# A change to a kernel

A Trainium2 kernel in raw Bass for eight cores. Each change is traced through the code before it is run; then its result is given, and at the end why.

## The inputs

From the reference program:

~~~python
kernel_name = 'mk_sandwich_d1_jaxref_1024_8fa582'
~~~

The reference program's inputs, by name, type and shape, before any split over the cores:

~~~text
L0_attn_x: float32 [8, 4096, 1024]
L0_ffn_slot_init: float32 [64, 1024]
L0_ffn_w1: float32 [2048, 512]
L0_ffn_b1: float32 [512]
L0_ffn_w2: float32 [512, 64]
L0_ffn_b2: float32 [64]
L0_ffn_tau: float32 [1]
L0_ffn_Wih: float32 [3072, 1024]
L0_ffn_Whh: float32 [3072, 1024]
L0_ffn_bih: float32 [3072]
L0_ffn_bhh: float32 [3072]
L0_ffn_wq: float32 [1024, 256]
L0_ffn_bq: float32 [256]
L0_ffn_wk: float32 [1024, 256]
L0_ffn_bk: float32 [256]
L0_ffn_wv: float32 [1024, 1024]
L0_ffn_bv: float32 [1024]
L0_ffn_ln_g: float32 [1024]
L0_ffn_ln_b: float32 [1024]
L0_ffn_wvp: float32 [1024, 1024]
L0_ffn_bvp: float32 [1024]
L0_ffn_wo: float32 [1024, 1024]
L0_ffn_bo: float32 [1024]
~~~

## The kernel

This version passes the check below. Parts that the changes do not touch are left out, as marked.

~~~python
import numpy as np
import ml_dtypes
import concourse.bass as bass
import concourse.mybir as mybir
from concourse.bass_utils import run_bass_kernel_spmd
from contextlib import ExitStack
F32 = mybir.dt.float32
BF16 = mybir.dt.bfloat16
AF = mybir.ActivationFunctionType
OP = mybir.AluOpType
AX = mybir.AxisListType.X
P = 128
NT = 32
NP = NT // 2
D = 1024
H = 512
NS = 64
DQ = 256
EPS = 1e-5
ROOT_EPS = EPS ** 0.5
NCORES = 8
NX1 = 5
GROUPS = (0, 1, 2, 3, 4, 6, 8, 10, 12, 16, 20, 24, 28, NT)
NX3 = 8
GC = 4
NW = 3
NSP = 4
NMID = 3
NCHUNK = 52
NG = NCHUNK // GC
ROWS = ("bhr", "bhz", "bhn", "bir", "biz", "bin", "bv", "g", "b", "bo")
NROW = 2 * len(ROWS)
SELECT = {"r": ("bhr", "bir"), "z": ("bhz", "biz"), "hn": ("bhn",), "in": ("bin",), "bv": ("bv",),
          "g": ("g",), "b": ("b",), "bo0": 0, "bo1": 1}
NSEL = len(SELECT)
def _build():
    nc = bass.Bass("TRN2", target_bir_lowering=False, dynamic_dma_scratch_size=4096)
    def din(name, shp, dt=F32):
        return nc.dram_tensor(name, shp, dt, kind="ExternalInput").ap()
    x_d = din("x", [NP, P, 2 * D])
    out_d = nc.dram_tensor("out", [NT * P, D], F32, kind="ExternalOutput").ap()
# ... lines 42 to 51 left out
    x2_d = nc.dram_tensor("x2", [NSP, P, 2 * D], F32, kind="Internal").ap()
# ... lines 53 to 59 left out
    def row(ap, n, parts):
        return ap.rearrange("(o j) -> o j", o=1).broadcast_to((parts, n))
    es = ExitStack()
    with es:
        sbt = lambda name, shp, dt=F32: es.enter_context(nc.sbuf_tensor(name, shp, dt))
        sem = lambda name: es.enter_context(nc.semaphore(name))
# ... lines 66 to 92 left out
        bn6 = sbt("bn6", [P, 24])
        bqk = sbt("bqk_s", [P, 12])
        wsl = sbt("wsl", [P, NW * GC * D], BF16)
        x1b = sbt("x1b", [P, NX1 * D], BF16)
        tri, upr, one, eye = (cmat[:, k * P:(k + 1) * P] for k in range(4))
        R0 = es.enter_context(nc.psum_tensor("R0", [P, D], F32))
        R1 = es.enter_context(nc.psum_tensor("R1", [P, D], F32))
        R2 = es.enter_context(nc.psum_tensor("R2", [P, D], F32))
        R3 = es.enter_context(nc.psum_tensor("R3", [P, D], F32))
        RR = [R0, R1, R2, R3]
        SI = R2[:, 0:H]
        XB = R2[:, H:D].bitcast(BF16)
        BA = R3[:, 0:H]
        BB = R3[:, H:D]
        SPARE = R0[:, H:D]
        DN = R1[:, 0:1]
        ea = ExitStack()
        sba = lambda name, shp, dt=F32: ea.enter_context(nc.sbuf_tensor(name, shp, dt))
# ... lines 111 to 127 left out
        sbm = lambda name, shp, dt=F32: em.enter_context(nc.sbuf_tensor(name, shp, dt))
        msl = sbm("msl", [P, NMID * GC * D], BF16)
        spk = x1b[:, 4 * D:5 * D].bitcast(F32)
        c_ps = sbm("cps", [P, P])
        aT = sbm("aT", [P, NP * P], BF16)
        siT = sbm("siT", [P, H], BF16)
        svd = sbm("svd", [P, D], BF16)
        snb = svd[:, 0:H]
        snT = svd[:, H:D]
        vb = siT
        svT = x1b[:, 4 * D:5 * D]
        svf = wsl[:, 8 * D:10 * D].bitcast(F32)
        qd = sbm("qd", [P, 2 * P], BF16)
        kTs = sbm("kTs", [P, 2 * NS], BF16)
        ebd = sbm("ebd", [P, P], BF16)
        ebT = sbm("ebT", [P, P], BF16)
        sm = sbm("smx", [P, 16])
        st3 = sbm("st3", [P, 4])
        em.close()
        pr = gh[:, 0:H]
        pz = gh[:, H:D]
        hn = gh[:, D:D + H]
        yv = pr
        def xs(j):
            return sb_x[:, j * D:(j + 1) * D]
        def x1s(j):
            return x1b[:, (j % NX1) * D:(j % NX1 + 1) * D]
        def x3s(j):
            return x3b[:, (j % NX3) * D:(j % NX3 + 1) * D]
        def pair(p):
            return sb_x[:, 2 * p * D:2 * (p + 1) * D]
        def slot(g):
            if NW <= g < NW + NSP:
                return pair(g - NW).bitcast(BF16)
            ten, k = ((wsl, g) if g < NW else (x1b, 0) if g == 7 else (msl, g - 8) if g < 11 else (wsl, g - 11))
            return ten[:, k * GC * D:(k + 1) * GC * D]
        def wch(c):
            return slot(c // GC)[:, (c % GC) * D:(c % GC + 1) * D]
# ... lines 166 to 171 left out
        s_rows = [sem(f"rows{k}") for k in range(2)]
        (s_st, s_w1a, s_w1b, s_w2, s_cmat, s_e2, s_tau, s_b1, s_b2, s_sel, s_bqk, s_spk, s_ps, s_out) = (
            sem(f"d_{n}") for n in ("st", "w1a", "w1b", "w2", "cmat", "e2", "tau", "b1", "b2", "sel", "bqk",
                                    "spk", "ps", "out"))
        s_set, s_r1, s_s2, s_r3, s_x3 = (sem(n) for n in ("set", "r1", "s2", "r3", "x3"))
        s_x1 = [sem("x1even"), sem("x1odd")]
# ... lines 178 to 182 left out
        s_sqc, s_sqx, s_gA, s_gB, s_exp, s_gh = (
            sem(n) for n in ("sqc", "sqx", "gA", "gB", "exp", "gh"))
        (s_dn, s_siT0, s_pr, s_pz, s_pn, s_alT, s_snT0, s_qk, s_sc, s_pv, s_ebT0, s_sco, s_gb, s_psm, s_yT0, s_pvp, s_po) = (sem("m_" + n) for n in ("dn", "siT0", "pr", "pz", "pn", "alT", "snT0", "qk", "sc", "pv", "ebT0", "sco",
                                          "gb", "psm", "yT0", "pvp", "po"))
        (s_siT, s_ebd0, s_gates, s_snT, s_qk1, s_soft, s_norm, s_yT, s_svT, s_mean, s_svd0) = (
            sem("m_" + n) for n in ("siT", "ebd0", "gates", "snT", "qk1", "soft", "norm", "yT", "svT", "mean", "svd0"))
        (s_tr_r, s_tr_z, s_tr_n, s_aT, s_eb, s_vb, s_msq, s_svf, s_svd1, s_yrs) = (
            sem("m_" + n) for n in ("tanh_r", "tanh_z", "tanh_n", "aT", "eb", "vb", "msq", "svf", "svd1",
                                    "yrs"))
        s_tp, s_tq, s_tv, s_ts, s_tf = (sem("t_" + n) for n in ("prod", "sqr", "var", "scale", "sum"))
        def group(j):
            return max(k for k, a in enumerate(GROUPS) if a <= j)
        def xin(j):
            return s_xin[j if j < 2 else j - j % 2]
        NQ = NT // 4
        LOAD_AT = {2: (2,), 4: (0, 1, 3), 5: (4, 5, 6), 7: (7,)}
        GATE_AT = {4: 0, 6: 1, 8: 2}
        turns = list(range(2 * NSP, NT)) + list(range(2 * NSP))
        def a_bank(i):
            return {NP - 3: R0[:, 0:H], NP - 2: R0[:, H:D], NP - 1: R1[:, H:D]}.get(i, BA)
        def b_bank(i):
            return R1[:, 0:H] if i == NP - 2 else BB
        def LG(i):
            return R0[:, 0:2 * NS] if i == NP - 1 else BA[:, 0:2 * NS]
        def by4(ap):
            return ap.rearrange("p (t s) -> p t s", s=NS)
        def sp_program(s):
            def load_x(a, n):
                o = a % 2 * D
                s.dma_start(out=sb_x[:, a * D:(a + n) * D], in_=x_d[a // 2, :, o:o + n * D]).then_inc(s_xin[a], 16)
# ... lines 213 to 215 left out
            load_x(4, 2)
            load_x(6, 2)
            s.wait_ge(s_w1a, 16)
            for a in range(8, 24, 2):
                load_x(a, 2)
            def spill(p):
                s.wait_ge(s_x2, 2 * p + 2)
                s.dma_start(out=x2_d[p], in_=pair(p)).then_inc(s_spill[p], 16)
            for g in range(2):
                s.wait_ge(s_gate, g + 1)
                load_x(24 + 4 * g, 2)
                load_x(26 + 4 * g, 2)
            for p in range(NSP):
                spill(p)
            s.dma_start(out=bqk[:], in_=bqk_d).then_inc(s_bqk, 16)
            s.wait_ge(s_cum, NT)
            s.dma_start(out=spk, in_=spk_d).then_inc(s_spk, 16)
            s.wait_ge(s_al, NP // 2)
            s.wait_ge(s_si, NT)
            s.wait_ge(s_sqx, NT)
            s.dma_start(out=c_ps[:], in_=cps_d).then_inc(s_ps, 16)
            for p in range(NSP):
                s.wait_ge(s_spill[p], 16)
                if p == 0:
                    s.wait_ge(s_pz, 2)
                elif p < 3:
                    s.wait_ge(s_pn, p)
                else:
                    s.wait_ge(s_qk, 1)
                s.wait_ge(s_wm[12], 16)
                s.dma_start(out=pair(p), in_=x2_d[p]).then_inc(s_back[p], 16)
            for u, j in enumerate(turns):
                s.wait_ge(s_tf, u + 1)
                s.dma_start(out=out_r[:, j, :], in_=xs(j)).then_inc(s_out, 16)
            s.wait_ge(s_out, 16 * NT)
        def pool_program(g):
            def load(name_sem, out, in_):
                g.dma_start(out=out, in_=in_).then_inc(name_sem, 16)
            def load_group(name_sem, out, in_):
                load(name_sem, out.rearrange("p (k c) -> p k c", c=2 * D), in_.rearrange("k p c -> p k c"))
            def load_whh(n):
                for u in range(2):
                    load_group(s_whh[n][u], whh_at[n][:, u * GC * D:(u + 1) * GC * D], whh_d[n, u])
            def stats_pow(k):
                a, b = GROUPS[k], GROUPS[k + 1]
                g.wait_ge(s_var, k + 1)
                g.tensor_tensor(r1[:, a:b], r1[:, a:b], half[:, 0:b - a], op=OP.pow).then_inc(s_r1, 1)
            def make_x1(j):
                if not 0 <= j < NT:
                    return
                if j in GROUPS:
                    g.wait_ge(s_r1, group(j) + 1)
                if j >= NX1:
                    g.wait_ge(s_cum, j - NX1 + 3)
                g.tensor_scalar(x1s(j), xs(j), nm[:, j:j + 1], r1[:, j:j + 1],
                                op0=OP.add, op1=OP.mult).then_inc(s_x1[j % 2], 1)
            def scale2(j):
                if not 0 <= j < NT:
                    return
                g.wait_ge(s_sqc, j + 1)
                g.tensor_tensor(s2[:, j:j + 1], s2[:, j:j + 1], half[:, 0:1], op=OP.pow).then_inc(s_s2, 1)
            def root3(j):
                if not 0 <= j < NT:
                    return
                g.wait_ge(s_sqx, j + 1)
                g.tensor_tensor(r3[:, j:j + 1], r3[:, j:j + 1], half[:, 0:1], op=OP.pow).then_inc(s_r3, 1)
            def make_x3(j):
                if not 0 <= j < NT:
                    return
                g.wait_ge(s_r3, j + 1)
                if j == 4:
                    g.wait_ge(s_c0, 1)
                if j >= NX3:
                    g.wait_ge(s_si, j - NX3 + 1)
                g.tensor_scalar(x3s(j), xs(j), nm[:, j:j + 1], r3[:, j:j + 1],
                                op0=OP.add, op1=OP.mult).then_inc(s_x3, 1)
            load(s_st, sT[:], st_d)
            g.memset(rowf, 0.0).then_inc(s_set, 1)
# ... lines 294 to 398 left out
            g.wait_ge(s_norm, 6)
            g.tensor_tensor(sm[:, 10:11], sm[:, 9:10], half[:, 0:1], op=OP.pow).then_inc(s_yrs, 1)
            for u, j in enumerate(turns):
                g.wait_ge(s_tq, u + 1)
                g.tensor_scalar(s2[:, j:j + 1], sq[:, j:j + 1], EPS, 1.0, op0=OP.add, op1=OP.mult).then_inc(s_tv, 1)
                g.wait_ge(s_tv, u + 1)
                g.tensor_tensor(s2[:, j:j + 1], s2[:, j:j + 1], half[:, 0:1], op=OP.pow).then_inc(s_ts, 1)
        def dve_program(v):
            def halves(j):
                if not 0 <= j < NT:
                    return
                b = bn6[:, (j % 2) * 12:(j % 2) * 12 + 12]
                v.wait_ge(xin(j), 16)
                v.bn_stats(b[:, 0:6], sb_x[:, j * D:j * D + H])
                v.bn_stats(b[:, 6:12], sb_x[:, j * D + H:(j + 1) * D]).then_inc(s_bn, 1)
            def moments(j):
                if not 0 <= j < NT:
                    return
                v.wait_ge(s_bn, j + 1)
                v.bn_aggr(mv[:, 2 * j:2 * j + 2], bn6[:, (j % 2) * 12:(j % 2) * 12 + 12]).then_inc(s_agg, 1)
            def scales(k):
                a, b = GROUPS[k], GROUPS[k + 1]
                mvp = mv[:, 2 * a:2 * b].rearrange("p (t k) -> p t k", k=2)
                v.wait_ge(s_agg, b)
                v.tensor_scalar(r1[:, a:b], mvp[:, :, 1], EPS, None, op0=OP.add)
                v.tensor_scalar(nm[:, a:b], mvp[:, :, 0], -1.0, None, op0=OP.mult).then_inc(s_var, 1)
                v.tensor_scalar(nb[:, a:b], mvp[:, :, 0], -1.0 / 32.0, ROOT_EPS / 32.0,
                                op0=OP.mult, op1=OP.add).then_inc(s_nb, 1)
            def make_x2(j):
                if not 0 <= j < NT:
                    return
                v.wait_ge(s_s2, j + 1)
                v.scalar_tensor_tensor(xs(j), RR[j % 2][:], s2[:, j:j + 1], xs(j),
                                       op0=OP.mult, op1=OP.add).then_inc(s_x2, 1)
            def evac_t(j):
                if not 0 <= j < NT:
                    return
                v.wait_ge(s_tr, j + 1)
                v.tensor_copy(xTv[:, j // 2 % 2, :, j % 2, :],
                              XB.rearrange("p (c k) -> p c k", k=P)).then_inc(s_xT, 1)
            def top(i):
                if not 0 <= i < NP:
                    return
                lg = LG(i)
                v.wait_ge(s_lg, i + 1)
                if i == 0:
                    v.wait_ge(s_b2, 16)
                v.tensor_tensor(by4(lg), by4(lg), b2b[:].unsqueeze(1).broadcast_to((P, 2, NS)),
                                op=OP.add).then_inc(s_log, 1)
            def top8(i):
                if not 0 <= i < NP:
                    return
                v.wait_ge(s_log, i + 1)
                for t2 in range(2):
                    v.max(out=m8[:, 8 * t2:8 * t2 + 8], in_=LG(i)[:, t2 * NS:(t2 + 1) * NS]).then_inc(s_top, 1)
            def lower(i):
                if not 0 <= i < NP:
                    return
                for t2 in range(2):
                    o = (2 * (i % 2) + t2) * NS
                    v.wait_ge(s_top, 2 * i + t2 + 1)
                    v.tensor_scalar(db[:, o:o + NS], LG(i)[:, t2 * NS:(t2 + 1) * NS],
                                    m8[:, 8 * t2 + 7:8 * t2 + 8], -1e30, op0=OP.is_lt, op1=OP.mult).then_inc(s_low, 1)
            def distance(i):
                if not 0 <= i < NP:
                    return
                for t2 in range(2):
                    o = (2 * (i % 2) + t2) * NS
                    v.wait_ge(s_low, 2 * i + t2 + 1)
                    v.scalar_tensor_tensor(db[:, o:o + NS], LG(i)[:, t2 * NS:(t2 + 1) * NS],
                                           m8[:, 8 * t2:8 * t2 + 1], db[:, o:o + NS],
                                           op0=OP.subtract, op1=OP.add).then_inc(s_dist, 1)
            def weigh_sum(i):
                if 0 <= i < NP and i % 2:
                    v.wait_ge(s_exp, i // 2 + 1)
                    v.tensor_reduce(zb[:], by4(eb[:]), axis=AX, op=OP.add).then_inc(s_wgt, 1)
            def weigh_over(i):
                if 0 <= i < NP and i % 2:
                    v.wait_ge(s_wgt, 2 * (i // 2) + 1)
                    v.reciprocal(rz[:], zb[:]).then_inc(s_wgt, 1)
            def weigh(i):
                if 0 <= i < NP and i % 2:
                    k = i // 2
                    v.wait_ge(s_wgt, 2 * k + 2)
                    v.tensor_tensor(by4(alpha[:, 4 * k * NS:4 * (k + 1) * NS]), by4(eb[:]),
                                    rz[:].unsqueeze(2).broadcast_to((P, 4, NS)), op=OP.mult).then_inc(s_al, 1)
            def slot_mean():
                v.wait_ge(s_st, 16)
                v.tensor_reduce(smf[:], by4(sT[:]), axis=AX, op=OP.add).then_inc(s_smT, 1)
                v.wait_ge(s_smT, 1)
                v.tensor_scalar(smT[:], smf[:], 1.0 / NS, None, op0=OP.mult).then_inc(s_smT, 1)
            def bias_rows():
                v.wait_ge(s_set, 3)
                v.wait_ge(s_rows[0], 16)
                v.wait_ge(s_rows[1], 16)
                v.tensor_copy(brow[0:32, :], rowf[0:32, :]).then_inc(s_brow, 1)
                v.tensor_copy(rowh, rowf[32:64, :]).then_inc(s_bhi, 1)
                v.wait_ge(s_bhi, 1)
                v.tensor_tensor(brow[32:64, :], rowf[32:64, :], rowh, op=OP.subtract).then_inc(s_brow, 1)
            def tau_row():
                v.wait_ge(s_tau, 16)
                v.tensor_reduce(tmp[:, 0:1], tau[:], axis=AX, op=OP.max,
                                apply_absolute_value=True).then_inc(s_itau, 1)
                v.wait_ge(s_itau, 1)
                v.tensor_scalar(tmp[:, 1:2], tmp[:, 0:1], 0.1, None, op0=OP.add).then_inc(s_itau, 1)
                v.wait_ge(s_itau, 2)
                v.reciprocal(itau[:], tmp[:, 1:2]).then_inc(s_itau, 1)
            def hidden_bias():
                v.wait_ge(s_c0, 1)
                v.wait_ge(s_b1, 16)
                v.tensor_tensor(hbias[:], SI[:, 0:4], b1c[:], op=OP.add).then_inc(s_hbias, 1)
# ... lines 510 to 635 left out
                distance(i)
            weigh_sum(NP - 1)
            weigh_over(NP - 1)
            weigh(NP - 1)
            v.wait_ge(s_dn, 2)
            v.tensor_scalar(dnr, DN, 1e-8, None, op0=OP.add).then_inc(s_siT, 1)
            v.wait_ge(s_siT, 1)
            v.reciprocal(dnr, dnr).then_inc(s_siT, 1)
            v.wait_ge(s_siT, 2)
            v.wait_ge(s_si, NT)
            v.wait_ge(s_sqx, NT)
            v.tensor_scalar(snb, SI, dnr, None, op0=OP.mult).then_inc(s_siT, 1)
            def turned(dst):
                xv = XB[:, 0:4 * P].rearrange("p (k h s) -> p k h s", h=2, s=NS)
                return dst.rearrange("p (h k s) -> p k h s", h=2, k=4), xv
            v.memset(ebd[:], 0.0).then_inc(s_ebd0, 1)
            v.memset(st3[:, 3:4], EPS).then_inc(s_ebd0, 1)
            v.wait_ge(s_siT0, 1)
            v.tensor_copy(*turned(siT[:])).then_inc(s_siT, 1)
            v.wait_ge(s_pr, 2)
            v.wait_ge(s_gh, 3)
            v.tensor_tensor(pr, BA, pr, op=OP.add).then_inc(s_gates, 1)
            v.wait_ge(s_tr_r, 1)
            v.scalar_tensor_tensor(hn, pr, 1.0, hn, op0=OP.add, op1=OP.mult).then_inc(s_gates, 1)
            v.wait_ge(s_pz, 2)
            v.tensor_tensor(pz, BB, pz, op=OP.add).then_inc(s_gates, 1)
            v.wait_ge(s_pn, 2)
            v.wait_ge(s_gates, 2)
            v.scalar_tensor_tensor(hn, hn, 0.5, R0[:, 0:H], op0=OP.mult, op1=OP.add).then_inc(s_gates, 1)
            v.wait_ge(s_tr_z, 1)
            v.tensor_scalar(pr, pz, -0.5, 0.5, op0=OP.mult, op1=OP.add).then_inc(s_gates, 1)
            v.wait_ge(s_spk, 16)
            v.scalar_tensor_tensor(spk, pz, 1.0, spk, op0=OP.add, op1=OP.mult).then_inc(s_gates, 1)
            v.wait_ge(s_tr_n, 1)
            v.wait_ge(s_gates, 5)
            v.tensor_tensor(hn, hn, pr, op=OP.mult).then_inc(s_gates, 1)
            v.wait_ge(s_gates, 7)
            v.scalar_tensor_tensor(snb, spk, 0.5, hn, op0=OP.mult, op1=OP.add).then_inc(s_gates, 1)
            v.wait_ge(s_gates, 8)
            v.scalar_tensor_tensor(hn, spk, 0.5, hn, op0=OP.mult, op1=OP.add).then_inc(s_gates, 1)
            v.wait_ge(s_snT0, 1)
            v.tensor_copy(*turned(snT)).then_inc(s_snT, 1)
            v.wait_ge(s_qk, 1)
            v.wait_ge(s_bqk, 16)
            for k in range(2):
                v.tensor_scalar(qd[:, k * P:(k + 1) * P].rearrange("p (u s) -> p u s", s=NS),
                                R0[:, k * NS:(k + 1) * NS].unsqueeze(1).broadcast_to((P, 2, NS)), bqk[:, k:k + 1],
                                1.0 / 16.0, op0=OP.add, op1=OP.mult).then_inc(s_qk1, 1)
                v.tensor_scalar(kTs[:, k * NS:(k + 1) * NS], R0[:, (2 + k) * NS:(3 + k) * NS], bqk[:, 2 + k:3 + k],
                                None, op0=OP.add).then_inc(s_qk1, 1)
            v.wait_ge(s_sc, 1)
            v.tensor_reduce(sm[:, 0:1], R1[:, H:H + NS], axis=AX, op=OP.max).then_inc(s_soft, 1)
            v.wait_ge(s_soft, 1)
            v.tensor_scalar(sm[:, 1:2], sm[:, 0:1], -1.0, None, op0=OP.mult).then_inc(s_soft, 1)
            v.wait_ge(s_eb, 2)
            v.reciprocal(sm[:, 3:4], sm[:, 2:3]).then_inc(s_soft, 1)
            v.wait_ge(s_ebT0, 1)
            v.tensor_copy(ebT[:], XB[:, 0:P]).then_inc(s_soft, 1)
            v.wait_ge(s_sco, 1)
            v.wait_ge(s_soft, 3)
            v.wait_ge(s_gates, 9)
            v.scalar_tensor_tensor(yv, BB, sm[:, 3:4], hn, op0=OP.mult, op1=OP.add).then_inc(s_norm, 1)
            v.wait_ge(s_norm, 1)
            v.bn_stats(bn6[:, 0:6], yv).then_inc(s_norm, 1)
            v.wait_ge(s_norm, 2)
            v.bn_aggr(st3[:, 0:2], bn6[:, 0:6]).then_inc(s_norm, 1)
            v.wait_ge(s_norm, 3)
            v.tensor_tensor(st3[:, 2:3], st3[:, 0:1], st3[:, 0:1], op=OP.mult).then_inc(s_norm, 1)
            v.wait_ge(s_psm, 1)
            v.tensor_scalar(sm[:, 7:8], R1[:, H:H + 1], -1.0, None, op0=OP.mult).then_inc(s_norm, 1)
            v.wait_ge(s_norm, 5)
            v.wait_ge(s_msq, 1)
            v.scalar_tensor_tensor(sm[:, 9:10], R1[:, H:H + 1], sm[:, 7:8], sm[:, 8:9],
                                   op0=OP.mult, op1=OP.add).then_inc(s_norm, 1)
            v.wait_ge(s_gb, 2)
            v.scalar_tensor_tensor(yv, yv, sm[:, 7:8], SI, op0=OP.add, op1=OP.mult).then_inc(s_norm, 1)
            v.wait_ge(s_norm, 7)
            v.wait_ge(s_yrs, 1)
            v.scalar_tensor_tensor(snb, yv, sm[:, 10:11], R1[:, 0:H], op0=OP.mult, op1=OP.add).then_inc(s_norm, 1)
            v.wait_ge(s_yT0, 1)
            v.tensor_copy(*turned(siT[:])).then_inc(s_yT, 1)
            for m in range(2):
                v.wait_ge(s_pvp, m + 1)
                v.tensor_tensor(svT[:, m * GC * P:(m + 1) * GC * P].rearrange("p (k u s) -> p k u s", u=2, s=NS),
                                (BA, BB)[m][:, 0:GC * NS].rearrange("p (k s) -> p k s", s=NS)
                                .unsqueeze(2).broadcast_to((P, GC, 2, NS)),
                                bqk[:, 4 + m * GC:4 + (m + 1) * GC].unsqueeze(2).unsqueeze(3)
                                .broadcast_to((P, GC, 2, NS)), op=OP.add).then_inc(s_svT, 1)
            v.wait_ge(s_svf, 2)
            v.tensor_scalar(sm[:, 13:14], sm[:, 11:12], sm[:, 12:13], -1.0 / D,
                            op0=OP.add, op1=OP.mult).then_inc(s_mean, 1)
            v.wait_ge(s_mean, 1)
            v.tensor_scalar(svd[:, 0:H], svf[:, 0:H], sm[:, 13:14], None, op0=OP.add).then_inc(s_svd0, 1)
            for u, j in enumerate(turns):
                v.wait_ge(s_ts, u + 1)
                if j < 2 * NSP and j % 2 == 0:
                    v.wait_ge(s_back[j // 2], 16)
                v.scalar_tensor_tensor(xs(j), RR[u % 4][:], s2[:, j:j + 1], xs(j),
                                       op0=OP.mult, op1=OP.add).then_inc(s_tf, 1)
        def act_program(a):
            def load(name_sem, out, in_):
                a.dma_start(out=out, in_=in_).then_inc(name_sem, 16)
            def sq_c(j):
                if not 0 <= j < NT:
                    return
                if j == 0:
                    a.wait_ge(s_e2, 16)
                else:
                    a.wait_ge(s_sqc, j)
                a.wait_ge(s_cum, j + 1)
                a.activation(junk[:, 0:D], RR[j % 2][:], AF.Square, scale=1.0 / 32.0, bias=c_e2[:, j:j + 1],
                             accum_out=sq[:, j:j + 1]).then_inc(s_sqc, 1)
            def sq_x(j):
                if not 0 <= j < NT:
                    return
                a.wait_ge(s_x2, j + 1)
                if j in GROUPS:
                    a.wait_ge(s_nb, group(j) + 1)
                if j:
                    a.wait_ge(s_sqx, j)
                a.activation(junk[:, D:2 * D], xs(j), AF.Square, scale=1.0 / 32.0, bias=nb[:, j:j + 1],
                             accum_out=vr[:, j:j + 1]).then_inc(s_sqx, 1)
            def gelu(bank, jc):
                for q in range(2):
                    t = a.activation(htb[:, (jc + q) * 2 * P:(jc + q + 1) * 2 * P], bank[:, q * 2 * P:(q + 1) * 2 * P],
                                     AF.Gelu, bias=hbias[:, jc + q:jc + q + 1])
                return t
            def gelu_a(i):
                if 0 <= i < NP:
                    a.wait_ge(s_hA, i + 1)
                    if i == 0:
                        a.wait_ge(s_hbias, 1)
                    gelu(a_bank(i), 0).then_inc(s_gA, 1)
            def gelu_b(i):
                if 0 <= i < NP:
                    a.wait_ge(s_hB, i + 1)
                    if i == NP - 1:
                        a.wait_ge(s_lg, NP - 1)
                    gelu(b_bank(i), 2).then_inc(s_gB, 1)
            def exps(k):
                if k == 0:
                    a.wait_ge(s_itau, 3)
                a.wait_ge(s_dist, 4 * k + 4)
                a.activation(eb[:], db[:], AF.Exp, scale=itau[:]).then_inc(s_exp, 1)
            def keep_gate(g):
                a.wait_ge(s_gate, g + 1)
                a.activation(gh[:, g * H:(g + 1) * H], BB, AF.Identity).then_inc(s_gh, 1)
            a.preload_act_table(AF.Gelu)
            load(s_cmat, cmat[:], cmat_d)
# ... lines 785 to 837 left out
                a.preload_act_table(AF.Gelu)
                gelu_b(2 * q + 2)
                gelu_a(2 * q + 2)
                sq_x(4 * q + 9)
                sq_c(4 * q + 11)
                sq_x(4 * q + 10)
                sq_c(4 * q + 12)
            gelu_b(NP - 3)
            sq_x(NT - 1)
            gelu_a(NP - 3)
            a.preload_act_table(AF.Exp)
            exps(NQ - 2)
            a.preload_act_table(AF.Gelu)
            gelu_b(NP - 2)
            gelu_a(NP - 2)
            gelu_b(NP - 1)
            gelu_a(NP - 1)
            a.preload_act_table(AF.Exp)
            exps(NQ - 1)
            a.wait_ge(s_al, NP // 2)
            a.preload_act_table(AF.Exp)
            a.wait_ge(s_gates, 1)
            a.activation(pr, pr, AF.Tanh, scale=0.5).then_inc(s_tr_r, 1)
            a.wait_ge(s_gates, 3)
            a.activation(pz, pz, AF.Tanh, scale=0.5).then_inc(s_tr_z, 1)
            a.wait_ge(s_gates, 4)
            a.activation(hn, hn, AF.Tanh).then_inc(s_tr_n, 1)
            def keep_alpha_t(q):
                a.wait_ge(s_alT, q + 1)
                a.activation(aT[:, 4 * q * P:4 * (q + 1) * P], SPARE.bitcast(BF16)[:, 0:4 * P],
                             AF.Identity).then_inc(s_aT, 1)
            keep_alpha_t(0)
            keep_alpha_t(1)
            keep_alpha_t(2)
            a.wait_ge(s_soft, 2)
            for h in range(2):
                a.activation(ebd[h * NS:(h + 1) * NS, h * NS:(h + 1) * NS], R1[h * NS:(h + 1) * NS, H:H + NS], AF.Exp,
                             bias=sm[h * NS:(h + 1) * NS, 1:2],
                             accum_out=sm[h * NS:(h + 1) * NS, 2:3]).then_inc(s_eb, 1)
            a.wait_ge(s_pv, 2)
            a.activation(vb[:], BA, AF.Identity).then_inc(s_vb, 1)
            keep_alpha_t(3)
            a.wait_ge(s_psm, 2)
            a.activation(sm[:, 8:9], BA[:, 0:1], AF.Identity).then_inc(s_msq, 1)
            for h in range(2):
                a.wait_ge(s_po, h + 1)
                a.activation(svf[:, h * H:(h + 1) * H], R0[:, h * H:(h + 1) * H], AF.Identity,
                             accum_out=sm[:, 11 + h:12 + h]).then_inc(s_svf, 1)
            a.wait_ge(s_mean, 1)
            a.activation(svd[:, H:D], svf[:, H:D], AF.Identity, bias=sm[:, 13:14]).then_inc(s_svd1, 1)
            for u, j in enumerate(turns):
                a.wait_ge(s_tp, u + 1)
                if u:
                    a.wait_ge(s_tq, u)
                a.activation(svT, RR[u % 4][:], AF.Square, scale=1.0 / 32.0,
                             accum_out=sq[:, j:j + 1]).then_inc(s_tq, 1)
        def pe_program(e):
            def cumsum(j):
                if not 0 <= j < NT:
                    return
                R = RR[j % 2]
                if j >= 2:
                    e.wait_ge(s_x2, j - 1)
                    for h in range(2):
                        e.matmul(R[:, h * H:(h + 1) * H], upr, x1s(j - 2)[:, h * H:(h + 1) * H],
                                 start=False, stop=False, skip_group_check=True)
                if j >= 1:
                    for h in range(2):
                        e.matmul(R[:, h * H:(h + 1) * H], one, x1s(j - 1)[:, h * H:(h + 1) * H],
                                 start=(j == 1), stop=False, skip_group_check=True)
                else:
                    e.wait_ge(s_cmat, 16)
                e.wait_ge(s_x1[j % 2], j // 2 + 1)
                e.matmul(R[:, 0:H], tri, x1s(j)[:, 0:H], start=(j == 0), stop=True, skip_group_check=True)
                e.matmul(R[:, H:D], tri, x1s(j)[:, H:D], start=(j == 0), stop=True,
                         skip_group_check=True).then_inc(s_cum, 1)
            def trans(j):
                if not 0 <= j < NT:
                    return
                e.wait_ge(s_x3, j + 1)
                if j:
                    e.wait_ge(s_xT, j)
                for dc in range(8):
                    t = e.transpose(XB[:, dc * P:(dc + 1) * P], x3s(j)[:, dc * P:(dc + 1) * P], eye)
                t.then_inc(s_tr, 1)
            def hidden(i, bank, jcs):
                for q, jc in enumerate(jcs):
                    ob = bank[:, q * 2 * P:(q + 1) * 2 * P]
                    for dc in range(8):
                        t = e.matmul(ob, w1a[:, dc * H + jc * P:dc * H + (jc + 1) * P],
                                     xT[:, (8 * (i % 2) + dc) * 2 * P:(8 * (i % 2) + dc + 1) * 2 * P],
                                     start=(q == 0 and dc == 0), stop=(dc == 7), skip_group_check=True)
                return t
            def hidden_a(i):
# ... lines 932 to 943 left out
            def hidden_b(i):
                if not 0 <= i < NP:
                    return
                e.wait_ge(s_xT, 2 * i + 2)
                if i in GATE_AT:
                    e.wait_ge(s_gh, GATE_AT[i] + 1)
                if i == NP - 2:
                    e.wait_ge(s_x2, NT)
                elif i == NP - 1:
                    e.wait_ge(s_gB, NP - 2)
                hidden(i, b_bank(i), (2, 3)).then_inc(s_hB, 1)
            def logits(i):
# ... lines 956 to 963 left out
                for t2 in range(2):
                    for jc in range(4):
                        t = e.matmul(LG(i)[:, t2 * NS:(t2 + 1) * NS],
                                     htb[:, jc * 2 * P + t2 * P:jc * 2 * P + (t2 + 1) * P],
                                     w2[:, jc * NS:(jc + 1) * NS], start=(t2 == 0 and jc == 0), stop=(jc == 3),
                                     skip_group_check=True)
                t.then_inc(s_lg, 1)
            def slot_in(j):
                if not 0 <= j < NT:
                    return
                if j % 4 == 0:
                    e.wait_ge(s_al, j // 4 + 1)
                for h in range(2):
                    t = e.matmul(SI[h * NS:(h + 1) * NS, :], alpha[:, j * NS:(j + 1) * NS],
                                 x3s(j)[:, h * H:(h + 1) * H], start=(j == 0), stop=(j == NT - 1),
                                 skip_group_check=True)
                t.then_inc(s_si, 1)
            def add_rows(out, what, first=True):
                k = list(SELECT).index(what)
                return e.matmul(out, csel[:, k * P:(k + 1) * P], brow[:], start=first, stop=False,
                                skip_group_check=True)
            def gate_h(g):
                if g == 0:
                    e.wait_ge(s_sel, 16)
                    e.wait_ge(s_brow, 2)
                add_rows(BB, ("r", "z", "hn")[g])
                for dc in range(8):
                    if dc % GC == 0:
                        e.wait_ge(s_whh[g][dc // GC], 16)
                    for h in range(2):
                        t = e.matmul(BB[h * NS:(h + 1) * NS, :], sT[:, dc * NS:(dc + 1) * NS],
                                     whh_at[g][:, dc * D + h * H:dc * D + (h + 1) * H], start=False, stop=(dc == 7),
                                     skip_group_check=True)
                t.then_inc(s_gate, 1)
            def const_sum():
                e.wait_ge(s_w1b, 16)
                e.wait_ge(s_smT, 2)
                for jc in range(4):
                    for dc in range(8):
                        t = e.matmul(SI[:, jc:jc + 1], w1b[:, dc * H + jc * P:dc * H + (jc + 1) * P], smT[:, dc:dc + 1],
                                     start=(jc == 0 and dc == 0), stop=(dc == 7), skip_group_check=True)
                t.then_inc(s_c0, 1)
            def busy(n, bank):
                for _ in range(n):
                    e.matmul(bank, one, cmat[:], start=True, stop=True, skip_group_check=True)
            def weight_sum(tiles):
                for j in tiles:
                    for h in range(2):
                        t = e.matmul(DN[h * NS:(h + 1) * NS, :], alpha[:, j * NS:(j + 1) * NS], one[:, 0:1],
                                     start=(j == 0), stop=(j == NT - 1), skip_group_check=True)
                t.then_inc(s_dn, 1)
            cumsum(0)
# ... lines 1016 to 1090 left out
            busy(3, SPARE)
            def proj(bank, lhs, c0, done, a=0, b=8, first=False):
                for dc in range(a, b):
                    if dc % GC == 0:
                        e.wait_ge(s_wm[(c0 + dc) // GC], 16)
                    for h in range(2):
                        t = e.matmul(bank[h * NS:(h + 1) * NS, :], lhs[:, dc * NS:(dc + 1) * NS],
                                     wch(c0 + dc)[:, h * H:(h + 1) * H], start=(first and dc == 0),
                                     stop=(dc == 7), skip_group_check=True)
                    if dc % GC == GC - 1:
                        t.then_inc(done, 1)
            def alpha_t(q):
                if q:
                    e.wait_ge(s_aT, q)
                for k in range(4):
                    t = e.transpose(SPARE.bitcast(BF16)[:, k * P:(k + 1) * P],
                                    alpha[:, (4 * q + k) * P:(4 * q + k + 1) * P], eye)
                t.then_inc(s_alT, 1)
            def turn(src, done):
                for k in range(4):
                    t = e.transpose(XB[:, k * P:(k + 1) * P], src[:, k * P:(k + 1) * P], eye)
                t.then_inc(done, 1)
            add_rows(R0[:, 0:H], "in")
            e.wait_ge(s_siT, 3)
            turn(snb, s_siT0)
            e.wait_ge(s_siT, 4)
            proj(BA, siT, 0, s_pr, first=True)
            proj(BB, siT, 8, s_pz, first=True)
            proj(R0[:, 0:H], siT, 16, s_pn)
            alpha_t(0)
            e.wait_ge(s_gates, 3)
            busy(2, BB)
            alpha_t(1)
            add_rows(BA, "bv")
            e.wait_ge(s_gates, 8)
            turn(snb, s_snT0)
            e.wait_ge(s_snT, 1)
            e.wait_ge(s_wm[6], 16)
            for m in range(4):
                for dc in range(8):
                    o = (dc % 2) * H + m * P
                    t = e.matmul(R0[:, m * NS:(m + 1) * NS], wch(24 + dc // 2)[:, o:o + P],
                                 snT[:, dc * NS:(dc + 1) * NS], start=(m == 0 and dc == 0), stop=(dc == 7),
                                 skip_group_check=True)
            t.then_inc(s_qk, 1)
            alpha_t(2)
            proj(BA, snT, 28, s_pv, 0, GC)
            e.wait_ge(s_qk1, 4)
            e.matmul(R1[:, H:H + NS], qd[:, 0:P], kTs[:, 0:NS], start=True, stop=False)
            e.matmul(R1[:, H:H + NS], qd[:, P:2 * P], kTs[:, NS:2 * NS], start=False, stop=True).then_inc(s_sc, 1)
            proj(BA, snT, 28, s_pv, GC, 8)
            e.wait_ge(s_eb, 2)
            e.wait_ge(s_ebd0, 1)
            e.transpose(XB[:, 0:P], ebd[:], eye).then_inc(s_ebT0, 1)
            alpha_t(3)
            busy(2, BB)
            e.wait_ge(s_soft, 4)
            e.wait_ge(s_vb, 1)
            e.matmul(BB, ebT[:], vb[:], start=True, stop=True).then_inc(s_sco, 1)
            add_rows(SI, "g").then_inc(s_gb, 1)
            add_rows(R1[:, 0:H], "b").then_inc(s_gb, 1)
            e.wait_ge(s_aT, 4)
            e.wait_ge(s_ps, 16)
            e.wait_ge(s_ebd0, 2)
            e.matmul(BA[:, 0:1], c_ps[:], st3[:, 3:4], start=True, stop=False, skip_group_check=True)
            busy(4, SPARE)
            e.wait_ge(s_norm, 3)
            e.matmul(R1[:, H:H + 1], c_ps[:], st3[:, 0:1], start=True, stop=True).then_inc(s_psm, 1)
            e.matmul(BA[:, 0:1], c_ps[:], st3[:, 1:2], start=False, stop=False, skip_group_check=True)
            e.wait_ge(s_norm, 4)
            e.matmul(BA[:, 0:1], c_ps[:], st3[:, 2:3], start=False, stop=True, skip_group_check=True).then_inc(s_psm, 1)
            busy(8, SPARE)
            for h in range(2):
                add_rows(R0[:, h * H:(h + 1) * H], f"bo{h}")
            e.wait_ge(s_norm, 8)
            turn(snb, s_yT0)
            busy(3, BB)
            e.wait_ge(s_wm[9], 16)
            e.wait_ge(s_wm[10], 16)
            e.wait_ge(s_yT, 1)
            for m in range(8):
                for dc in range(8):
                    t = e.matmul((BA, BB)[m // GC][:, m % GC * NS:(m % GC + 1) * NS], wch(36 + dc)[:, m * P:(m + 1) * P],
                                 siT[:, dc * NS:(dc + 1) * NS], start=(m % GC == 0 and dc == 0), stop=(dc == 7),
                                 skip_group_check=True)
                if m % GC == GC - 1:
                    t.then_inc(s_pvp, 1)
            busy(2, SI)
            for h in range(2):
                for dc in range(8):
                    if dc % GC == 0:
                        e.wait_ge(s_wm[(44 + dc) // GC], 16)
                        e.wait_ge(s_svT, dc // GC + 1)
                    t = e.matmul(R0[:, h * H:(h + 1) * H], svT[:, dc * P:(dc + 1) * P],
                                 wch(44 + dc)[:, h * H:(h + 1) * H], start=False, stop=(dc == 7),
                                 skip_group_check=True)
                t.then_inc(s_po, 1)
            e.wait_ge(s_svd0, 1)
            e.wait_ge(s_svd1, 1)
            for u, j in enumerate(turns):
                R = RR[u % 4]
# ... lines 1192 to 1194 left out
                for h in range(2):
                    t = e.matmul(R[:, h * H:(h + 1) * H], aT[r:r + NS, (j // 2) * P:(j // 2 + 1) * P],
                                 svd[r:r + NS, h * H:(h + 1) * H], start=True, stop=True)
                t.then_inc(s_tp, 1)
        blk = es.enter_context(nc.Block())
        @blk.sync
        def _(s):
            sp_program(s)
        @blk.gpsimd
        def _(g):
            pool_program(g)
        @blk.vector
        def _(v):
            dve_program(v)
        @blk.scalar
        def _(a):
            act_program(a)
        @blk.tensor
        def _(e):
            pe_program(e)
    return nc
def _consts():
    tri = np.triu(np.ones((P, P)))
    cm = np.concatenate([tri, np.ones((P, P)) - tri, np.ones((P, P)), np.eye(P)], axis=1)
    t = np.arange(NT * P, dtype=np.float64).reshape(NT, P).T
    e2 = (EPS ** 0.5 * (t + 1.0) / 32.0).astype(np.float32)
    k = np.arange(P) % NS
    ps = (0.5 * (k[:, None] == k[None, :])).astype(np.float32)
    sel = np.zeros((NS, NSEL, P))
    for k, what in enumerate(SELECT.values()):
        for base in (0, 32):
            if isinstance(what, int):
                sel[base + 2 * ROWS.index("bo") + what, k, :] = 1.0
                continue
            for name in what:
                for h in range(2):
                    sel[base + 2 * ROWS.index(name) + h, k, h * NS:(h + 1) * NS] = 1.0
    sel = sel.reshape(NS, NSEL * P).astype(ml_dtypes.bfloat16)
    return cm.astype(ml_dtypes.bfloat16), np.ascontiguousarray(e2), ps, sel
def _chunks(w):
    return np.ascontiguousarray(w.reshape(8, P, w.shape[1]))
def kernel(**inputs):
    nc = _build()
    f = {k.replace("L0_ffn_", ""): np.ascontiguousarray(np.asarray(v, dtype=np.float32))
         for k, v in inputs.items()}
    x = f["L0_attn_x"]
    cm, e2, ps, sel = _consts()
    pm = lambda w: np.ascontiguousarray(w.reshape(-1, P, w.shape[1]).transpose(1, 0, 2).reshape(P, -1))
    two = lambda w: np.ascontiguousarray(w.reshape(GC, 2, P, H).transpose(0, 2, 1, 3)).reshape(GC, P, D)
    twos = lambda w: np.ascontiguousarray(
        np.moveaxis(w.reshape(w.shape[:-3] + (2, 2, P, D)), -3, -2)).reshape(w.shape[:-3] + (2, P, 2 * D))
    by_pair = lambda w: np.ascontiguousarray(w.reshape(NP, 2, P, D).transpose(0, 2, 1, 3)).reshape(NP, P, 2 * D)
    wihT = f["Wih"].T
    whhT = f["Whh"].T
    wqk = np.concatenate([f["wq"], f["wk"]], axis=1)
    wmid = np.concatenate(
        [_chunks(np.ascontiguousarray(wihT[:, g * D:(g + 1) * D])) for g in range(3)]
        + [wqk.reshape(4, 2, P, H).transpose(0, 2, 1, 3).reshape(4, P, D)]
        + [_chunks(f[k]) for k in ("wv", "wvp", "wo")], axis=0)
    shared = {
        "w1a": twos(two(f["w1"][:D])), "w1b": twos(two(f["w1"][D:])), "w2": pm(f["w2"]),
        "b1": np.ascontiguousarray(f["b1"].reshape(4, P).T), "b2": f["b2"], "tau": f["tau"],
        "slotT": pm(np.ascontiguousarray(f["slot_init"].T)),
        "slotP": np.concatenate([f["slot_init"][:, :H], f["slot_init"][:, H:]], axis=0),
        "whh": twos(np.stack([_chunks(whhT[:, g * D:(g + 1) * D]) for g in range(3)]).reshape(3, 2, GC, P, D)),
        "wmid": twos(wmid.reshape(NG, GC, P, D)),
        "rows": np.concatenate([f["bhh"], f["bih"]] + [f[k] for k in ("bv", "ln_g", "ln_b", "bo")])
        .reshape(NROW, H),
        "bqk": np.ascontiguousarray(np.concatenate([f["bq"].reshape(2, P), f["bk"].reshape(2, P), f["bvp"].reshape(8, P)]).T),
        "c_mat": cm, "c_e2": e2, "c_ps": ps, "c_sel": sel,
    }
    in_maps = [dict(shared, x=by_pair(x[c])) for c in range(NCORES)]
    res = run_bass_kernel_spmd(nc, in_maps, core_ids=list(range(NCORES)))
    return np.stack([r["out"] for r in res.results], axis=0)
~~~

## The check

Each version is built for the chip and then run in the instruction-level simulator with its race detector on. The run must end, and the outputs must be finite and agree with the reference within bounds. A version can fail by a data race, a semaphore race, a deadlock, NaN or inf, wrong values, a read of memory that it has not written, or a refusal by the build. The simulator fills memory that was never written with NaN and refuses most reads of bytes that still belong to an earlier tile.

## Change 1, to the kernel above

~~~diff
--- before.py
+++ after.py
@@ -237,9 +237,9 @@
             for p in range(NSP):
                 s.wait_ge(s_spill[p], 16)
                 if p == 0:
-                    s.wait_ge(s_pz, 2)
+                    s.wait_ge(s_pn, 2)
                 elif p < 3:
-                    s.wait_ge(s_pn, p)
+                    s.wait_ge(s_pz, p)
                 else:
                     s.wait_ge(s_qk, 1)
                 s.wait_ge(s_wm[12], 16)
@@ -657,21 +657,20 @@
             v.tensor_tensor(pr, BA, pr, op=OP.add).then_inc(s_gates, 1)
             v.wait_ge(s_tr_r, 1)
             v.scalar_tensor_tensor(hn, pr, 1.0, hn, op0=OP.add, op1=OP.mult).then_inc(s_gates, 1)
-            v.wait_ge(s_pz, 2)
-            v.tensor_tensor(pz, BB, pz, op=OP.add).then_inc(s_gates, 1)
             v.wait_ge(s_pn, 2)
             v.wait_ge(s_gates, 2)
             v.scalar_tensor_tensor(hn, hn, 0.5, R0[:, 0:H], op0=OP.mult, op1=OP.add).then_inc(s_gates, 1)
+            v.wait_ge(s_pz, 2)
+            v.tensor_tensor(pz, BB, pz, op=OP.add).then_inc(s_gates, 1)
+            v.wait_ge(s_tr_n, 1)
+            v.wait_ge(s_spk, 16)
+            v.tensor_tensor(spk, spk, hn, op=OP.subtract).then_inc(s_gates, 1)
             v.wait_ge(s_tr_z, 1)
-            v.tensor_scalar(pr, pz, -0.5, 0.5, op0=OP.mult, op1=OP.add).then_inc(s_gates, 1)
-            v.wait_ge(s_spk, 16)
+            v.wait_ge(s_gates, 5)
             v.scalar_tensor_tensor(spk, pz, 1.0, spk, op0=OP.add, op1=OP.mult).then_inc(s_gates, 1)
-            v.wait_ge(s_tr_n, 1)
-            v.wait_ge(s_gates, 5)
-            v.tensor_tensor(hn, hn, pr, op=OP.mult).then_inc(s_gates, 1)
+            v.wait_ge(s_gates, 6)
+            v.scalar_tensor_tensor(snb, spk, 0.5, hn, op0=OP.mult, op1=OP.add).then_inc(s_gates, 1)
             v.wait_ge(s_gates, 7)
-            v.scalar_tensor_tensor(snb, spk, 0.5, hn, op0=OP.mult, op1=OP.add).then_inc(s_gates, 1)
-            v.wait_ge(s_gates, 8)
             v.scalar_tensor_tensor(hn, spk, 0.5, hn, op0=OP.mult, op1=OP.add).then_inc(s_gates, 1)
             v.wait_ge(s_snT0, 1)
             v.tensor_copy(*turned(snT)).then_inc(s_snT, 1)
@@ -681,19 +680,15 @@
                 v.tensor_scalar(qd[:, k * P:(k + 1) * P].rearrange("p (u s) -> p u s", s=NS),
                                 R0[:, k * NS:(k + 1) * NS].unsqueeze(1).broadcast_to((P, 2, NS)), bqk[:, k:k + 1],
                                 1.0 / 16.0, op0=OP.add, op1=OP.mult).then_inc(s_qk1, 1)
-                v.tensor_scalar(kTs[:, k * NS:(k + 1) * NS], R0[:, (2 + k) * NS:(3 + k) * NS], bqk[:, 2 + k:3 + k],
-                                None, op0=OP.add).then_inc(s_qk1, 1)
             v.wait_ge(s_sc, 1)
-            v.tensor_reduce(sm[:, 0:1], R1[:, H:H + NS], axis=AX, op=OP.max).then_inc(s_soft, 1)
-            v.wait_ge(s_soft, 1)
-            v.tensor_scalar(sm[:, 1:2], sm[:, 0:1], -1.0, None, op0=OP.mult).then_inc(s_soft, 1)
+            v.tensor_reduce(sm[:, 1:2], R1[:, H:H + NS], axis=AX, op=OP.max, negate=True).then_inc(s_soft, 1)
             v.wait_ge(s_eb, 2)
             v.reciprocal(sm[:, 3:4], sm[:, 2:3]).then_inc(s_soft, 1)
             v.wait_ge(s_ebT0, 1)
             v.tensor_copy(ebT[:], XB[:, 0:P]).then_inc(s_soft, 1)
             v.wait_ge(s_sco, 1)
-            v.wait_ge(s_soft, 3)
-            v.wait_ge(s_gates, 9)
+            v.wait_ge(s_soft, 2)
+            v.wait_ge(s_gates, 8)
             v.scalar_tensor_tensor(yv, BB, sm[:, 3:4], hn, op0=OP.mult, op1=OP.add).then_inc(s_norm, 1)
             v.wait_ge(s_norm, 1)
             v.bn_stats(bn6[:, 0:6], yv).then_inc(s_norm, 1)
@@ -859,17 +854,22 @@
             a.wait_ge(s_gates, 1)
             a.activation(pr, pr, AF.Tanh, scale=0.5).then_inc(s_tr_r, 1)
             a.wait_ge(s_gates, 3)
+            a.activation(hn, hn, AF.Tanh).then_inc(s_tr_n, 1)
+            a.wait_ge(s_gates, 4)
             a.activation(pz, pz, AF.Tanh, scale=0.5).then_inc(s_tr_z, 1)
-            a.wait_ge(s_gates, 4)
-            a.activation(hn, hn, AF.Tanh).then_inc(s_tr_n, 1)
             def keep_alpha_t(q):
                 a.wait_ge(s_alT, q + 1)
                 a.activation(aT[:, 4 * q * P:4 * (q + 1) * P], SPARE.bitcast(BF16)[:, 0:4 * P],
                              AF.Identity).then_inc(s_aT, 1)
             keep_alpha_t(0)
             keep_alpha_t(1)
+            a.wait_ge(s_qk, 1)
+            a.wait_ge(s_bqk, 16)
+            for k in range(2):
+                a.activation(kTs[:, k * NS:(k + 1) * NS], R0[:, (2 + k) * NS:(3 + k) * NS], AF.Identity,
+                             bias=bqk[:, 2 + k:3 + k]).then_inc(s_qk1, 1)
             keep_alpha_t(2)
-            a.wait_ge(s_soft, 2)
+            a.wait_ge(s_soft, 1)
             for h in range(2):
                 a.activation(ebd[h * NS:(h + 1) * NS, h * NS:(h + 1) * NS], R1[h * NS:(h + 1) * NS, H:H + NS], AF.Exp,
                              bias=sm[h * NS:(h + 1) * NS, 1:2],
@@ -1115,14 +1115,14 @@
             turn(snb, s_siT0)
             e.wait_ge(s_siT, 4)
             proj(BA, siT, 0, s_pr, first=True)
-            proj(BB, siT, 8, s_pz, first=True)
-            proj(R0[:, 0:H], siT, 16, s_pn)
+            proj(R0[:, 0:H], siT, 8, s_pn)
+            proj(BB, siT, 16, s_pz, first=True)
             alpha_t(0)
-            e.wait_ge(s_gates, 3)
+            e.wait_ge(s_gates, 4)
             busy(2, BB)
             alpha_t(1)
             add_rows(BA, "bv")
-            e.wait_ge(s_gates, 8)
+            e.wait_ge(s_gates, 7)
             turn(snb, s_snT0)
             e.wait_ge(s_snT, 1)
             e.wait_ge(s_wm[6], 16)
@@ -1144,7 +1144,7 @@
             e.transpose(XB[:, 0:P], ebd[:], eye).then_inc(s_ebT0, 1)
             alpha_t(3)
             busy(2, BB)
-            e.wait_ge(s_soft, 4)
+            e.wait_ge(s_soft, 3)
             e.wait_ge(s_vb, 1)
             e.matmul(BB, ebT[:], vb[:], start=True, stop=True).then_inc(s_sco, 1)
             add_rows(SI, "g").then_inc(s_gb, 1)
@@ -1248,7 +1248,7 @@
     whhT = f["Whh"].T
     wqk = np.concatenate([f["wq"], f["wk"]], axis=1)
     wmid = np.concatenate(
-        [_chunks(np.ascontiguousarray(wihT[:, g * D:(g + 1) * D])) for g in range(3)]
+        [_chunks(np.ascontiguousarray(wihT[:, g * D:(g + 1) * D])) for g in (0, 2, 1)]
         + [wqk.reshape(4, 2, P, H).transpose(0, 2, 1, 3).reshape(4, P, D)]
         + [_chunks(f[k]) for k in ("wv", "wvp", "wo")], axis=0)
     shared = {
~~~

### Trace

1. The hunks in order.
 - SP: the pair 0 reload now waits `s_pn` 2, and pairs 1 and 2 wait `s_pz` 1 and 2.
 - DVE gates: a new order, with `spk - hn` replacing the `pr` factor. `s_gates` now ends at 8.
 - DVE scores: the two `kTs` writes are gone, `tensor_reduce` gets `negate=True`, and `s_soft` ends at 3. The `yv` waits become 2 and 8.
 - ACT: the tanh of `hn` precedes that of `pz`. Two Identity activations write `kTs` from R0 columns 128..255. The exp waits `s_soft` 1.
 - PE: `proj` of n (chunks 8..15, R0[:, 0:H]) precedes z (chunks 16..23, BB). Waits become `s_gates` 4 and 7, and `s_soft` 3.
 - Host: `wmid` order is (0, 2, 1).

2. Do weights match banks? The host puts r at chunks 0..7, n at 8..15, z at 16..23. `proj(R0[:, 0:H], siT, 8, s_pn)` reads n and adds to `add_rows(R0[:, 0:H], "in")`. `proj(BB, siT, 16, s_pz, first=True)` reads z. Biases `r` and `z` came through `gh` earlier. No PE write between `add_rows` and the n projection targets R0's first bank; `turn` writes XB, and r goes to BA. The accumulation bits therefore stay as needed.

3. Is a weight slot overwritten too soon? `slot(g)` maps groups 3, 4, 5, 6 to pairs 0..3. Group 3 is chunks 12..15, the second half of n, released at `s_pn` 2. Group 4 is chunks 16..19, the first half of z, released at `s_pz` 1. Group 5 is released at `s_pz` 2, and group 6 at `s_qk` 1. `elif p < 3: s.wait_ge(s_pz, p)` gives exactly 1 and 2. Parts of the weight-load code are left out, so any wait there is not guessed.

4. `s_gates` by hand.
 - 1: `pr = BA + pr`. ACT tanh of `pr` follows.
 - 2: `hn = (pr+1)*hn`, after `s_tr_r`.
 - 3: `hn = 0.5*hn + R0`, after `s_pn` 2 and gates 2.
 - 4: `pz = BB + pz`, after `s_pz` 2.
 - 5: `spk = spk - hn`, after `s_tr_n` and `s_spk`.
 - 6: `spk = (pz+1)*spk`, after `s_tr_z` and gates 5.
 - 7: `snb = 0.5*spk + hn`, after gates 6.
 - 8: the same value into `hn`, after gates 7.
 ACT waits 3 before tanh of `hn` and 4 before tanh of `pz`, so each reads finished data. All two-input SBUF operands start at partition 0.

5. Is the algebra the same? With z = 0.5(t+1), the result is n + 0.5(t+1)(h-n), which equals (1-z)n + zh. The old form gave that too. `pr` is no longer a factor. Its next writer is `yv`, after gates 8, well after the step 2 read.

6. Can PE overwrite a gate bank early? `busy(2, BB)` waits gates 4, the read of BB. `add_rows(BA, "bv")` follows the same wait, and BA was read at 1. The q/k matmuls into R0's first bank follow gates 7, past the read at 3. `turn(snb, s_snT0)` waits 7, the write of `snb`. Closed.

7. Is there a cycle? PE finishes n and z before waiting gates 4. DVE reaches 4 from `s_pn` 2 and `s_pz` 2. Gates 5 to 7 need the two ACT tanhs, which ACT issues before `keep_alpha_t(0)`. ACT then waits `s_alT` 1 and 2, both issued by PE before the q/k matmuls, and next `s_qk` 1. PE's `alpha_t(2)` needs only `s_aT` 2, already given by `keep_alpha_t(1)`. PE's `s_qk1` 4 needs two DVE and two ACT increments, each gated by `s_qk` and `s_bqk`. No cycle appears.

8. Can different increments meet `s_qk1` 4? In total DVE gives 2 and ACT gives 2, so the value 4 requires all four. The printed waiter uses only 4, so the order of increments does not matter.

9. `s_soft`: 1 is the negated max in `sm[:, 1:2]`, 2 the reciprocal, 3 `ebT`. ACT's exp waits 1, `yv` waits 2, and PE waits 3. `sm[:, 0:1]` has no other printed reader. A negated max gives the same bias as before, if `negate` negates the result; the Trainium skill does not say.

10. Are the ACT writes of `kTs` legal and ordered against older contents? The source is fp32 PSUM, the bias a [P, 1] fp32 column of `bqk` guarded by `s_bqk` 16, the output bf16 SBUF. `s_qk` follows PE's wait on gates 7, which follows DVE's waits on `s_si` NT and `s_sqx` NT. The sharing with earlier scratch is covered by those. The score matmul waits `s_qk1` 4, so `kTs` is written first.

11. Which engines now touch R0 after `s_qk`? DVE: `v.wait_ge(s_qk, 1)`, then `tensor_scalar(qd..., R0[:, k * NS:(k + 1) * NS]...)`, columns 0..63 then 64..127. ACT: `a.wait_ge(s_qk, 1)`, then `R0[:, (2 + k) * NS:(3 + k) * NS]`, columns 128..191 then 192..255. In bytes DVE covers 0..511 and ACT 512..1023 per partition. A bank is 2048 bytes, so both sit in R0's first bank, on all 128 partitions.

12. Does anything order the two pairs? DVE waits on `s_qk`, `s_bqk` and its own earlier work. ACT waits on `s_alT`, `s_qk`, `s_bqk`. Neither waits on the other's `s_qk1`; only PE does, at 4. DVE's earlier `s_tr_n` and `s_tr_z` waits and ACT's gates 4 precede both reads. The common release is `s_qk` 1, so overlap is likely. Before the change all four reads were on DVE's queue, so no second engine was present.

13. Is a pair of reads harmless because the columns differ? The Trainium skill's PSUM page says no: ScalarE and VectorE reading one bank in the same quadrant together raises a collision, disjoint columns included, and readers can get wrong data. Both reads cover all quadrants. Nothing here separates them.

14. Remaining PSUM places: the `R1[:, H:H + NS]` reads by DVE and ACT are ordered by `s_soft` 1. ACT's SPARE copies are in R0's second bank, apart from DVE's R0 reads. `add_rows(R0...)` later follows `s_qk1` 4. These close.

15. Weighing: gate order, slot reuse, counts and algebra hold. The fault left is the unordered ACT and DVE access to R0's first bank after `s_qk` 1. It does not change the arithmetic order, so whether it stops the run rests on the check counting a read-against-read bank conflict. The forecast is a PSUM bank conflict between the `qd` and `kTs` reads, with a pass as the near alternative.

Verdict before the run: it fails with a data race (chance of passing: 46 in 100).

### Result

The version failed with a data race.

~~~text
PsumBankConflict: PSUM bank conflict (core 0): DVE READ(R0) and the earlier Activation READ(R0) both use PSUM bank 0, partitions 0-31, and nothing orders them: the earlier instruction is Activation instruction #153 and engine DVE is only synchronized with Activation instructions through #151.
Prior Instruction I-1785 : ACT Activation out=[dt.bfloat16@kTs_set:[[128, 128], [1, 64]]] in=[dt.float32@R0_set+128:[[1024, 128], [1, 64]], dt.float32@bqk_s_set+2:[[12, 128], [1, 1]], 1, 0] func=ActivationFunctionType.Identity  update:S[m_qk1]++1
Current Instruction I-1312 : DVE TensorScalarPtr out=[dt.bfloat16@qd_set:[[256, 128], [1, 128]]] in=[dt.float32@R0_set:[[1024, 128], [0, 2], [1, 64]], dt.float32@bqk_s_set:[[12, 128], [1, 1]], 0.0625] op0=AluOpType.add reverse0=False op1=AluOpType.mult reverse1=False apply_transpose=False is_tensor_scalar_addr=False is_scalar_tensor_tensor=False is_tensor_tensor_scan=False negate_second_output=False  update:S[m_qk1]++1
~~~

## Trying a fix

Steps 11 to 13 found this fault. Activation #153 is the first `kTs` read (`R0_set+128`, bias `bqk_s_set+2`); the DVE instruction is the first `qd` read of `R0_set`, bank 0. ACT must wait for both `qd` increments of `s_qk1`, keeping the `kTs` work on ACT.

~~~diff
--- before.py
+++ after.py
@@ -866,4 +866,5 @@
             a.wait_ge(s_qk, 1)
             a.wait_ge(s_bqk, 16)
+            a.wait_ge(s_qk1, 2)
             for k in range(2):
                 a.activation(kTs[:, k * NS:(k + 1) * NS], R0[:, (2 + k) * NS:(3 + k) * NS], AF.Identity,
~~~

ACT's own two `s_qk1` increments follow the new wait, so 2 can only mean both `qd` writes are done, and PE's wait for 4 still counts all four. The `qd` writes need `s_qk` and `s_bqk`, and no ACT work behind the new wait, so no cycle arises. The remaining risk is a later fault that this conflict hid; the printed banks, gate counts and slots show none, so a pass is likely. Chance of passing: 90 in 100.

The patched version passed the check.

The run confirms the cure in the simulator; the patched version was not run on a chip. `a.wait_ge(s_qk1, 2)` orders ACT's two R0 reads after both `qd` reads and keeps the `kTs` work on ACT; it gives up their overlap. "ACT must wait for both `qd` increments" is too strong: DVE waiting for ACT's reads would order the pair too. No other printed place needs mending.

## Why change 1 failed

The deciding rule is on the Trainium skill's PSUM page: two engines must not access one bank and quadrant together, two reads and disjoint columns included. Before the change all four reads were on DVE, so no second engine read this bank there.

A run on the chip could also go wrong: the page reports an error status and wrong data for ScalarE reads colliding with VectorE reads. Whether these short reads would overlap in time on a chip was not measured.

The trace in hindsight. The forecast was right. Steps 11 to 13 decided it, and they hold. The result settles step 15's doubt whether the check counts a read against a read. The patched version passed with the reordered gates, the new `wmid` order, `negate=True` and the `kTs` activations on ACT kept, so the simulator raised nothing on steps 2 to 10. Step 3 left the unprinted weight loads unguessed; for the simulator that doubt is now closed. Step 9 left the effect of `negate` open, and the pass does not settle it: `sm[:, 1:2]` is the bias of the exp, and the division by the sum of the same exponentials cancels any finite bias that causes no overflow or underflow.

To carry over. When PSUM accesses move from one engine to another, compute the bank and the 32-partition quadrants of each moved and remaining access. Where two engines share a bank and a quadrant, look for semaphore waits that order them, even if both only read disjoint columns.
